# A change to a kernel

A Trainium2 kernel in raw Bass. Each change is traced through the code before it is run; then its result is given, and at the end why.

## The inputs

From the reference program:

~~~python
kernel_name = 'mk_adaln_d2_jaxref_r8_0af8b9'
~~~

The reference program's inputs, by name, type and shape:

~~~text
L0_attn_x: float32 [4, 1024, 128]
L0_attn_qkv_w: float32 [128, 384]
L0_attn_qkv_b: float32 [384]
L0_attn_out_w: float32 [128, 128]
L0_attn_out_b: float32 [128]
L0_attn_proj: float32 [16, 8, 64]
L0_ffn_Wr: float32 [128, 64]
L0_ffn_br: float32 [64]
L0_ffn_Wup: float32 [64, 128, 32]
L0_ffn_bup: float32 [64, 32]
L0_ffn_Wgate: float32 [64, 128, 32]
L0_ffn_bgate: float32 [64, 32]
L0_ffn_Wdown: float32 [64, 32, 128]
L0_ffn_bdown: float32 [64, 128]
L0_c: float32 [4, 128]
L0_wmod: float32 [128, 768]
L1_attn_W_qkv: float32 [384, 128]
L1_attn_W_out: float32 [128, 128]
L1_attn_b_out: float32 [128]
L1_ffn_w_gate: float32 [352, 128]
L1_ffn_w_up: float32 [352, 128]
L1_ffn_w_down: float32 [128, 352]
L1_c: float32 [4, 128]
L1_wmod: float32 [128, 768]
~~~

## The kernel

This version passes the check below. Parts that the changes do not touch are left out, as marked.

~~~python
from contextlib import ExitStack
import concourse.bass as bass
from concourse import mybir
F32 = mybir.dt.float32
F16 = mybir.dt.float16
BF16 = mybir.dt.bfloat16
U32 = mybir.dt.uint32
ALU = mybir.AluOpType
ACT = mybir.ActivationFunctionType
AX = mybir.AxisListType
ds = bass.ds
P = 128
NB = 4
L = 1024
T = NB * L
ST = 512
NC = L // P
WS = 64.0
NH, HD, MF = 16, 8, 64
E, HH = 64, 32
GS, NG = 64, T // 64
BUDGET = NG * 16
EBLK = E * HH // P
FS = 32768.0
LN_EPS = 1e-5
FIRST = 1
# ... lines 27 to 30 left out
    def __init__(self, eng, sem, turn=None, per=0, first=0):
        self.eng, self.sem, self.turn, self.per, self.n, self.first = eng, sem, turn, per, 0, first
# ... lines 33 to 39 left out
def split_mm(nc, out, w_hi, w_lo, x_hi, x_lo, start=True, stop=True):
    nc.tensor.matmul(out, w_hi, x_hi, start=start, stop=False)
    nc.tensor.matmul(out, w_lo, x_hi, start=False, stop=False)
    return nc.tensor.matmul(out, w_hi, x_lo, start=False, stop=stop)
# ... lines 44 to 49 left out
    step(nc.vector.tensor_reduce(sc, blocks(src), AX.X, ALU.max, apply_absolute_value=True))
# ... lines 51 to 64 left out
def program(nc, x, qkv_w, qkv_b, out_w, out_b, proj, Wr, br, Wup, bup, Wgate, bgate, Wdown, bdown,
            c0, wmod0, W_qkv1, W_out1, b_out1, w_gate, w_up, w_down, c1, wmod1, out):
    hidden = nc.dram_tensor("hidden", (P, T // ST, EBLK, ST), F32, kind="Internal").ap()
# ... lines 68 to 70 left out
    with ctx:
# ... lines 72 to 86 left out
            def sem(name):
                taken.append(stage.enter_context(nc.semaphore(name)))
                return taken[-1]
            stage.callback(clear)
            return sem, stand
        banks = ctx.enter_context(nc.psum_tensor("bank", [P, 8, ST], F32))
        bank = [banks[:, i, :] for i in range(8)]
        XT = sb("XT", [P, T])
        Hhi, Hlo = sb("Hhi", [P, T], F16), sb("Hlo", [P, T], F16)
# ... lines 96 to 111 left out
        RS = sb("RS", [P, T // 2])
        keys = sb("keys", [P, T // 2])
        F2 = sb("F2", [P, T], F16)
        Wu = [sb(f"Wu{j}", [P, E * HH], F16) for j in "hl"]
        Wg = [sb(f"Wg{j}", [P, E * HH], F16) for j in "hl"]
        Wd = sb("Wd", [P, EBLK, P])
        bu, bg = sb("bu", [P, EBLK]), sb("bg", [P, EBLK])
        bd = [sb(f"bd{j}", [P, P], F16) for j in "hl"]
        spread = sb("spread", [P, EBLK, P], F16)
        ones16 = sb("ones16", [P, P], F16)
# ... lines 122 to 125 left out
        def layer_norm_steps(tag, tmp, sem, l, j0, h32=None):
            NJ = 4
            def tb(name, dt=F32):
                return [tmp.enter_context(nc.sbuf_tensor(f"{tag}_{name}{j}", [P, ST], dt)) for j in range(NJ)]
# ... lines 130 to 201 left out
        with ExitStack() as tmp:
            sem, _ = scoped(tmp)
            ln_sem, ln_stand = scoped(tmp)
            def tb(name, shape, dt=F32):
                return tmp.enter_context(nc.sbuf_tensor(name, shape, dt))
# ... lines 207 to 392 left out
        SORTED_RUN = L // 2
# ... lines 394 to 422 left out
        class Router:
            def __init__(self, tag, tmp, sem):
                def tb(name, shape):
                    return tmp.enter_context(nc.sbuf_tensor(f"{tag}_{name}", shape, F32))
# ... lines 427 to 440 left out
            def variance(self, pe, ps, u):
                pe.wait_ge(*self.done(u, "sq"))
                nc.tensor.matmul(ps, mean_w[:], self.sq[:], start=True, stop=True).then_inc(self.s["var"], 1)
            def logits(self, pe, ps, s, u):
                pe.wait_ge(*self.done(u, "lo"))
                for k in range(4):
                    tk = slice(s * ST + k * P, s * ST + k * P + P)
                    m = split_mm(nc, ps[:, k * E:(k + 1) * E], Hhi[:, tk], Hlo[:, tk], Wrs[0][:], Wrs[1][:])
                m.then_inc(self.s["r"], 1)
            def scores_back(self, pe, ps, u):
                pe.wait_ge(*self.done(u, "pr"))
                for k in range(2):
                    t = nc.tensor.transpose(ps[:, k * P:(k + 1) * P],
                                            self.pr[:, 2 * k:2 * k + 2, :].rearrange("p c e -> p (c e)"), ident[:])
                t.then_inc(self.s["t"], 1)
# ... lines 456 to 460 left out
            def inverse_root(self, act, ps, u):
                if u > 0:
                    act.wait_ge(*self.done(u - 1, "xn"))
                act.wait_ge(*self.done(u, "var"))
                nc.scalar.activation(self.rs[:], ps, ACT.Ln, bias=eps_ln[:]).then_inc(self.s["ln"], 1)
                act.wait_ge(*self.done(u, "ln"))
                nc.scalar.activation(self.rs[:], self.rs[:], ACT.Exp, scale=-0.5).then_inc(self.s["rs"], 1)
# ... lines 468 to 492 left out
                nc.vector.tensor_tensor(Hlo[:, own], self.hf[:], Hhi[:, own], ALU.subtract).then_inc(self.s["lo"], 1)
            def less_maximum(self, dve, ps, u):
                step = Chain(dve, self.s["dve"], u, 4, FIRST)
                lg = self.pr
                if u > 0:
                    dve.wait_ge(*self.done(u - 1, "t"))
                dve.wait_ge(*self.done(u, "r"))
                step(nc.vector.scalar_tensor_tensor(
                    lg[:], ps[:, 0:4 * E].rearrange("p (c e) -> p c e", e=E), 1.0 / WS,
                    brb[:].unsqueeze(1).to_broadcast([P, 4, E]), ALU.mult, ALU.add))
                step(nc.vector.tensor_reduce(self.mx[:], lg[:], AX.X, ALU.max))
                nc.vector.tensor_tensor(lg[:], lg[:], self.mx[:].unsqueeze(2).to_broadcast([P, 4, E]),
                                        ALU.subtract).then_inc(self.s["lg"], 1)
# ... lines 506 to 513 left out
            def take_scores(self, dve, ps, s, u):
                dve.wait_ge(*self.done(u, "t"))
                nc.vector.tensor_copy(RS[:, s * 256:(s + 1) * 256], ps[:, 0:256]).then_inc(self.s["td"], 1)
        def causal_attention():
            NCH, NU = T // P, T // ST
            with ExitStack() as tmp:
                sem, stand = scoped(tmp)
                def tb(name, shape):
                    return tmp.enter_context(nc.sbuf_tensor("att_" + name, shape, F32))
# ... lines 523 to 540 left out
                rt = Router("att_rt", tmp, sem)
# ... lines 542 to 554 left out
                with nc.Block() as block:
# ... lines 556 to 561 left out
                    def _(pe):
                        def project(s):
                            cols = slice(s * ST, (s + 1) * ST)
# ... lines 565 to 614 left out
                        def state(t):
                            pe.wait_ge(*keys_out(t + 1))
                            pe.wait_ge(s_["vd"], FIRST + t // 4 + 1)
                            for h in range(NH):
                                half, p = h % 2, h // 2
# ... lines 620 to 653 left out
                        def chunk(t):
# ... lines 655 to 668 left out
                            if ph == 3:
                                if s + 1 < NU:
                                    pe.wait_ge(s_["vd"], FIRST + s + 2)
                                if s > 0:
                                    pe.wait_ge(*rt.logits_taken(s - 1))
# ... lines 674 to 720 left out
                    def _(act):
                        def projected(s):
                            if s > 1:
                                act.wait_ge(s_["kt"], FIRST + 2 * (4 * s - 4))
                            for i, dst in enumerate((q, k)):
                                act.wait_ge(s_["qk"], FIRST + 2 * s + i + 1)
                                nc.scalar.activation(dst[s % 2][:], psX[i], ACT.Identity, bias=bqk[:, i:i + 1],
                                                     scale=1.0 / WS).then_inc(s_["qke"], 1)
# ... lines 729 to 754 left out
                        def gated(s):
                            act.wait_ge(s_["Y"], FIRST + s + 1)
                            act.wait_ge(s_["xu"], FIRST + s)
                            nc.scalar.activation(yt[:], psM, ACT.Identity, bias=ga_bo[:, 0, s // 2:s // 2 + 1],
                                                 scale=mod[:, 0, 2, s // 2:s // 2 + 1]).then_inc(s_["yd"], 1)
# ... lines 760 to 795 left out
                    def _(dve):
                        def values(s):
# ... lines 798 to 802 left out
                            nc.vector.scalar_tensor_tensor(
                                v1[:, s % 2, :, :, 0:HD], psM.rearrange("p (c h e) -> p c h e", h=NH, e=HD), 1.0 / WS,
                                bv[:].rearrange("p (h e) -> p h e", e=HD).unsqueeze(1).to_broadcast([P, 4, NH, HD]),
                                ALU.mult, ALU.add).then_inc(s_["vd"], 1)
# ... lines 807 to 813 left out
                        def state(t):
                            dve.wait_ge(s_["S"], states(t) + 1)
                            dve.wait_ge(*chunks_out(t))
                            if t % NC == 0:
                                ins = nc.vector.tensor_copy(Ss[t % 2][:], psM[:, 256:ST])
                            else:
                                dve.wait_ge(s_["Sv"], states(t))
                                ins = nc.vector.tensor_tensor(Ss[t % 2][:], Ss[(t - 1) % 2][:], psM[:, 256:ST], ALU.add)
                            ins.then_inc(s_["Sv"], 1)
                        def divide(t):
# ... lines 824 to 826 left out
                            nc.vector.tensor_scalar(den[:], res[:, :, HD], 1e-6, None, ALU.add).then_inc(s_["den"], 1)
# ... lines 828 to 833 left out
                        def add_x(s):
                            cols = slice(s * ST, (s + 1) * ST)
                            dve.wait_ge(s_["yd"], FIRST + s + 1)
                            nc.vector.tensor_tensor(XT[:, cols], XT[:, cols], yt[:], ALU.add).then_inc(s_["xu"], 1)
# ... lines 838 to 852 left out
                        def chunk(t):
# ... lines 854 to 874 left out
                            if ph == 2:
                                if s + 1 < NU:
                                    values(s + 1)
                                if s > 0:
                                    rt.less_maximum(dve, psM, s - 1)
                            if ph == 3 and s > 0:
                                rt.take_scores(dve, psX[0], s - 1, s - 1)
                        values(0)
                        for t in range(NCH):
                            chunk(t)
                        divide(NCH - 1)
                        add_x(NU - 1)
        def route():
            ITEMS = T // ST * EBLK
            SHIFTS = (27, 23, 19, 15, 11, 7, 3, 0)
# ... lines 890 to 914 stand in the diff
                same_half = tb("same_half", [P, P], F16)
# ... lines 916 to 946 stand in the diff
                        a, z = slice(0, E), slice(E, P)
                        step(nc.gpsimd.memset(first_half[a, z], 1.0))
                        for h, o in ((a, z), (z, a)):
                            step(nc.gpsimd.memset(same_half[h, h], 1.0))
                            step(nc.gpsimd.memset(below[h, h], 1.0))
                            step(nc.gpsimd.affine_select(out=below[h, h], in_=below[h, h], compare_op=ALU.is_gt,
                                                         fill=0.0, base=0, pattern=[[1, E]], channel_multiplier=-1))
                            step(nc.gpsimd.memset(swap[h, o], 1.0))
                            step(nc.gpsimd.affine_select(out=swap[h, o], in_=swap[h, o], compare_op=ALU.is_equal,
                                                         fill=0.0, base=0, pattern=[[-1, E]], channel_multiplier=1))
                            step(nc.gpsimd.memset(same_e[h, :], 1.0))
                            step(nc.gpsimd.affine_select(out=same_e[h, :], in_=same_e[h, :], compare_op=ALU.is_equal,
# ... lines 959 to 1035 stand in the diff
                        for r in range(ROUNDS):
                            pe.wait_ge(s_cnt, FIRST + r + 1)
                            nc.tensor.matmul(bank[0][:, 0:16], ones16[:], cnt[:], start=True,
                                             stop=True).then_inc(s_tot, 1)
                            n = (r + 1) * IN_ROUNDS // ROUNDS - r * IN_ROUNDS // ROUNDS
# ... lines 1041 to 1078 stand in the diff
                            dve.wait_ge(s_pc, FIRST + N_MASKS)
                            nc.vector.tensor_scalar(bits[:, r, :], kk[:], float(1 << shift), None, ALU.mult)
                        for i in range(len(SORT_LOCAL)):
                            sort_local(dve, last, s_sort, FIRST, pads, (rt.done(0, "td"),), i, i + 1)
                            products(1)
                        dve.wait_ge(s_sort, FIRST + len(SORT_LOCAL))
                        cur, at = key[0], 0
                        def exchange(size, flip, cols=slice(0, W)):
                            nonlocal cur, at
                            at = 1 - at
                            step(compare_exchange(key[at][:, cols], cur[:, cols], size, flip))
                            cur = key[at]
                        for size, flip in MERGE:
                            exchange(size, flip, slice(2 * SORTED_RUN, W))
                            products(2)
                        assert at == 0
                        exchange(W, True)
                        products(2)
                        for size, _ in MERGE:
                            exchange(size, False)
                            if size > 2:
                                products(2)
                        assert at == 1
                        nc.vector.drain().then_inc(s_top, 1)
                        products(BY_DVE - made_n)
                        dve.wait_ge(s_sw, FIRST + 32)
                        nc.vector.tensor_tensor(key[0][0:E, :], key[1][0:E, :], other[0:E, ::-1], ALU.max)
                        step(nc.vector.tensor_tensor(key[0][E:P, :], key[1][E:P, :], other[E:P, ::-1], ALU.min))
                        cur, at = key[0], 0
                        m = W
                        while m > GS:
# ... lines 1110 to 1171 stand in the diff
                sem, stand = scoped(tmp)
                def tb(name, n, shape=[P, ST]):
                    return [tmp.enter_context(nc.sbuf_tensor(f"ex_{name}{j}", shape, F32)) for j in range(n)]
                pg, hh = tb("pg", 4, [P, 2, ST]), tb("hh", 4)
                rec, y = tb("rec", 2), tb("y", 1)[0]
                sq, rs, xn, hf = (tb(n, 1)[0] for n in ("sq", "rs", "xn", "hf"))
                psW, psY, psD = bank[0:4], bank[4:6], bank[6]
                psC, psV = bank[7], bank[6]
                s_W, s_hh, s_dn = ([sem(f"ex_{n}{j}") for j in range(4)] for n in ("W", "hh", "dn"))
                s_pg = [sem(f"ex_pg{i}") for i in range(4)]
                s_D, s_dd, s_rec, s_y, s_x = (sem("ex_" + n) for n in ("D", "dd", "rec", "y", "x"))
                s_cen, s_sq, s_var, s_ln, s_rs, s_xn, s_h, s_hi, s_lo = (
                    sem("ex_" + n) for n in ("cen", "sq", "var", "ln", "rs", "xn", "h", "hi", "lo"))
                def upto(eng, s, n):
                    if not isinstance(n, int) or n > 0:
                        eng.wait_ge(s, FIRST + n)
# ... lines 1188 to 1194 left out
                with nc.Block() as block:
                    @block.sync
                    def _(sp):
# ... lines 1198 to 1200 left out
                        def buffer_used(t, i):
                            for k in (2 * i, 2 * i + 1):
                                sp.wait_ge(s_hh[k % 4], FIRST + t * 4 + k // 4 + 1)
# ... lines 1204 to 1216 left out
                    def _(pe):
# ... lines 1218 to 1222 left out
                        def variance(t):
                            upto(pe, s_sq, t + 1)
                            nc.tensor.matmul(psV[:, :], mean_w[:], sq[:], start=True, stop=True).then_inc(s_var, 1)
                        def tile(t, j, b, before):
                            cols = ds(t * ST, ST)
                            for k in range(EBLK + AHEAD):
# ... lines 1229 to 1241 left out
                                if k >= AHEAD:
                                    n = k - AHEAD
                                    upto(pe, s_hh[n % 4], t * 4 + n // 4 + 1)
                                    nc.tensor.matmul(psY[j][:, :], Wd[:, n, :], hh[n % 4][:], start=False,
                                                     stop=n == EBLK - 1).then_inc(s_dn[n % 4], 1)
# ... lines 1247 to 1255 left out
                    def _(act):
                        def normal(t, b):
# ... lines 1258 to 1260 left out
                            nc.scalar.activation(rs[:], psV[:, :], ACT.Ln, bias=eps_ln[:]).then_inc(s_ln, 1)
                            upto(act, s_ln, t + 1)
                            nc.scalar.activation(rs[:], rs[:], ACT.Exp, scale=-0.5).then_inc(s_rs, 1)
                            upto(act, s_xn, t + 1)
                            act.nop(nofuse=True)
                            nc.scalar.activation(Hhi[:, ds(t * ST, ST)], xn[:], ACT.Identity,
                                                 bias=mod[:, 1, 0, ds(b, 1)],
                                                 scale=mod[:, 1, 1, ds(b, 1)]).then_inc(s_hi, 1)
# ... lines 1269 to 1275 left out
                    def _(dve):
                        def normalise(t, b):
# ... lines 1278 to 1282 left out
                            nc.vector.tensor_scalar(hf[:], xn[:], mod[:, 1, 1, ds(b, 1)], mod[:, 1, 0, ds(b, 1)],
                                                    ALU.mult, ALU.add).then_inc(s_h, 1)
                        def h_low(t):
                            own = ds(t * ST, ST)
                            upto(dve, s_hi, t + 1)
                            upto(dve, s_h, t + 1)
                            nc.vector.tensor_tensor(Hlo[:, own], hf[:], Hhi[:, own], ALU.subtract).then_inc(s_lo, 1)
                        def tile(t, j, b, before):
                            cols = ds(t * ST, ST)
                            for k in range(EBLK):
# ... lines 1293 to 1303 left out
                                if k in (2, 4, 6, 8):
                                    part = slice((k // 2 - 1) * P, k // 2 * P)
                                    upto(dve, s_dd, t + 1)
                                    nc.vector.reciprocal(rec[1][:, part], rec[0][:, part]).then_inc(s_rec, 1)
# ... lines 1308 to 1315 left out
                            nc.vector.scalar_tensor_tensor(XT[:, cols], y[:], mod[:, 0, 5, ds(b, 1)],
                                                           XT[:, cols], ALU.mult, ALU.add).then_inc(s_x, 1)
# ... lines 1318 to 1320 left out
        def linear_attention():
            EPS = 1e-6
            NT, CH = T // ST, ST // P
            with ExitStack() as tmp:
                sem, stand = scoped(tmp)
                def tb(name, shape):
                    return tmp.enter_context(nc.sbuf_tensor("la_" + name, shape, F32))
# ... lines 1328 to 1332 left out
                at, atT, ot = ([tb(f"{n}{j}", [P, ST]) for j in range(2)] for n in ("at", "atT", "ot"))
# ... lines 1334 to 1336 left out
                s_nd, s_dn, s_rd, s_at, s_t, s_tc, s_o, s_ot, s_x = (
                    sem("la_" + n) for n in ("nd", "dn", "rd", "at", "t", "tc", "o", "ot", "x"))
                def upto(eng, s, n):
                    if n > 0:
                        eng.wait_ge(s, FIRST + n)
                stand()
                psQ, psKV, psA = bank[0:2], bank[2:6], bank[6]
                with nc.Block() as block:
# ... lines 1345 to 1349 left out
                    def _(pe):
                        pe.wait_ge(s_one, FIRST + 4)
                        with pe.Fori(0, NB) as b:
                            for c in range(NC + 2):
# ... lines 1354 to 1360 left out
                                if c in (1, 5):
                                    j = c // 4
                                    cols = ds(b * L + j * ST, ST)
                                    pe.wait_ge(s_qd[j], FIRST + b)
                                    split_mm(nc, psQ[j][:, :], W1[0][:, 0:P], W1[1][:, 0:P], Hhi[:, cols],
                                             Hlo[:, cols]).then_inc(s_q[j], 1)
# ... lines 1367 to 1400 left out
                with nc.Block() as block:
# ... lines 1402 to 1434 left out
                    def _(act):
                        for t in range(NT + 1):
# ... lines 1437 to 1440 left out
                            if t > 0:
# ... lines 1442 to 1444 left out
                                nc.scalar.activation(ot[n % 2][:], psO[n % 2][:, :], ACT.Identity,
                                                     bias=ga_bo[:, 1, b:b + 1],
                                                     scale=mod[:, 1, 2, b:b + 1]).then_inc(s_ot, 1)
                    @block.vector
                    def _(dve):
                        for t in range(NT + 2):
# ... lines 1451 to 1463 left out
                            if t > 1:
                                own = slice((t - 2) * ST, (t - 1) * ST)
                                upto(dve, s_ot, t - 1)
                                nc.vector.tensor_tensor(XT[:, own], XT[:, own], ot[t % 2][:], ALU.add).then_inc(s_x, 1)
        def fp4_network():
            CH = ST // P
            NT = T // ST
            with ExitStack() as tmp:
                sem, stand = scoped(tmp)
                def tb(name, shape, dt=F32):
                    return tmp.enter_context(nc.sbuf_tensor("ff_" + name, shape, dt))
# ... lines 1475 to 1483 left out
                psG, psU = (bank[2], bank[4]), (bank[3], bank[5])
# ... lines 1485 to 1499 left out
                with nc.Block() as block:
                    @block.tensor
                    def _(pe):
# ... lines 1503 to 1520 left out
                        def hidden_back(t):
                            upto(pe, s_hq, t + 1)
                            for k, n in enumerate(NBLK):
                                upto(pe, s_e3, t * 3 + k)
                                for c in range(CH):
                                    at = c * I_FF + k * P
# ... lines 1527 to 1711 left out
~~~

## The check

Each version is built for the chip and then run in the instruction-level simulator with its race detector on. The run must end, and the outputs must be finite and agree with the reference within bounds. A version can fail by a data race, a semaphore race, a deadlock, NaN or inf, wrong values, a read of memory that it has not written, or a refusal by the build. The simulator fills memory that was never written with NaN and refuses most reads of bytes that still belong to an earlier tile.

## Change 1, to the kernel above

~~~diff
--- before.py
+++ after.py
@@ -890,25 +890,27 @@
             ROUNDS = len(SHIFTS)
             AT_SWAP = len(SORT_LOCAL) + 2 * len(MERGE) + 2 * len(MERGE)
             BY_DVE = AT_SWAP + 10
-            IN_ROUNDS = 12
+            IN_ROUNDS, AHEAD = 12, 9
+            NU_, NGT, NM = 9, 6, 4
             W = T // 2
             with ExitStack() as tmp:
                 sem, stand = scoped(tmp)
                 def tb(name, shape, dt=F32):
                     return tmp.enter_context(nc.sbuf_tensor("so_" + name, shape, dt))
                 other = tb("other", [P, W])
-                G, gmin = tb("G", [P, 32]), tb("gmin", [P, 32])
+                gmin = tb("gmin", [P, 32])
                 kk, th = tb("kk", [P, 16]), tb("th", [P, 16])
-                lo = tb("lo", [P, 1])
                 bits = tb("bits", [P, 8, 16], U32)
                 cmp_, cnt = tb("cmp", [P, 16, 32], BF16), tb("cnt", [P, 16], F16)
                 ok = tb("ok", [P, 16])
                 key = [keys, tb("key1", [P, W])]
                 gt, eq, sel = tb("gt", [P, 32], F16), tb("eq", [P, 32], F16), tb("sel", [P, 32], F16)
-                K, h01, ne = tb("K", [P, 1]), tb("h01", [P, 1]), tb("ne", [P, 1])
-                cum, pre, gm = tb("cum", [P, 32]), tb("pre", [P, 32]), tb("gm", [P, 32])
+                h01, ne, lo_s, cum = tb("h01", [P, 1]), tb("ne", [P, 1]), tb("lo", [P, 1]), tb("cum", [P, 32])
                 zero32 = tb("zero32", [P, 32])
-                vh, vo, v = tb("vh", [P, 1]), tb("vo", [P, 1]), tb("v", [P, 1])
+                vv, v = tb("vv", [P, 2]), tb("v", [P, 1])
+                above_v = tb("above_v", [P, W])
+                scr = bank[7]
+                G, lo, pre, gm, chosen = (scr[:, 32 * i:32 * i + n] for i, n in enumerate((32, 1, 32, 32, 32)))
                 cg, cg16, need = tb("cg", [P, 1]), tb("cg16", [P, 1], F16), tb("need", [P, 1])
                 ends, nd = tb("ends", [P, 16], F16), tb("nd", [P, 16])
                 below = tb("below", [P, P], F16)
@@ -916,31 +918,34 @@
                 first_half = tb("first_half", [P, P], F16)
                 same_e = tb("same_e", [P, P], F16)
                 swap = tb("swap", [P, P], F16)
-                u = [tb(f"u{i}", [P, ST]) for i in range(4)]
-                g = [tb(f"g{q}", [P, ST]) for q in range(2)]
-                made = [tb(f"made{i}", [P, ST]) for i in range(4)]
-                psU, psG = bank[4:6], bank[6:8]
-                s_U, s_G, s_u, s_g, s_made = ([sem(f"so_{n}{q}") for q in range(2)] for n in ("U", "G", "u", "g", "made"))
-                s_store = [sem(f"so_store{i}") for i in range(4)]
+                u = [tb(f"u{i}", [P, ST]) for i in range(NU_)]
+                g = [tb(f"g{i}", [P, ST]) for i in range(NGT)]
+                made = [tb(f"made{i}", [P, ST]) for i in range(NM)]
+                psU, psG = bank[1:4], bank[4:7]
+                s_U, s_G, s_u, s_g, s_made = (sem(f"so_{n}") for n in ("U", "G", "u", "g", "made"))
+                s_store = [sem(f"so_store{i}") for i in range(NM)]
                 fhi, flo = tb("fhi", [P, W], F16), tb("flo", [P, W], F16)
                 s_pc, s_dve, s_top = sem("so_pc"), sem("so_dve"), sem("so_top")
                 s_sw, s_cnt, s_tot = sem("so_sw"), sem("so_cnt"), sem("so_tot")
                 s_eq, s_pe, s_sel, s_ne = (sem("so_" + n) for n in ("eq", "pe", "sel", "ne"))
-                s_vh, s_vo, s_cg, s_cgt, s_ends, s_ofs, s_f, s_f2 = (
-                    sem("so_" + n) for n in ("vh", "vo", "cg", "cgt", "ends", "ofs", "f", "f2"))
-                N_MASKS = 23
+                s_fd, s_vh, s_vo, s_cg, s_cgt, s_ends, s_ofs, s_f, s_f2 = (
+                    sem("so_" + n) for n in ("fd", "vh", "vo", "cg", "cgt", "ends", "ofs", "f", "f2"))
+                N_MASKS = 22
                 last, LAST = NB - 1, T // ST - 1
                 rt = Router("so_rt", tmp, sem)
                 pads = [tb(f"pad{i}", [P, SORTED_RUN]) for i in range(2)]
                 s_sort = sem("so_sort")
-                def gates_copied(m):
-                    return max(0, m // 2 - (BY_DVE - m % 2 + 1) // 2)
+                def gate_taken(eng, m):
+                    if m >= BY_DVE:
+                        eng.wait_ge(s_g, FIRST + m - BY_DVE + 1)
+                    elif m >= 0:
+                        eng.wait_ge(s_made, FIRST + m + 1)
                 stand(dma=s_store)
                 with nc.allow_low_precision("counts up to 2048, exact in float16"), nc.Block() as block:
                     @block.gpsimd
                     def _(pool):
                         step = Chain(pool, s_pc, first=FIRST)
-                        for m in (below, same_half, first_half, same_e, swap, zero32, lo):
+                        for m in (below, same_half, first_half, same_e, swap, zero32):
                             step(nc.gpsimd.memset(m[:], 0.0))
                         step(nc.gpsimd.iota(kk[:], pattern=[[1, 16]], base=0, channel_multiplier=0,
                                             allow_small_or_imprecise_dtypes=True))
@@ -959,77 +964,79 @@
                                                          fill=0.0, base=0, pattern=[[0, 2], [-1, E]],
                                                          channel_multiplier=1))
                         assert step.n == N_MASKS
+                        pool.wait_ge(s_cnt, FIRST + 1)
                         for m in range(BY_DVE, ITEMS):
-                            q = m % 2
-                            pool.wait_ge(s_g[q], FIRST + gates_copied(m) + 1)
-                            pool.wait_ge(s_store[m % 4], 16 + 16 * (m // 4))
-                            nc.gpsimd.tensor_tensor(made[m % 4][:], u[m % 4][:], g[q][:],
-                                                    ALU.mult).then_inc(s_made[q], 1)
+                            pool.wait_ge(s_g, FIRST + m - BY_DVE + 1)
+                            pool.wait_ge(s_store[m % NM], 16 + 16 * (m // NM))
+                            nc.gpsimd.tensor_tensor(made[m % NM][:], u[m % NU_][:], g[(m - BY_DVE) % NGT][:],
+                                                    ALU.mult).then_inc(s_made, 1)
                     @block.scalar
                     def _(act):
                         rt.square(act, bank[0], 0)
-                        rt.inverse_root(act, bank[1], 0)
+                        rt.inverse_root(act, bank[7], 0)
                         rt.h_high(act, LAST, 0)
                         rt.exponent(act, 0)
                         for m in range(ITEMS):
-                            q, k = m % 2, m % EBLK
-                            act.wait_ge(s_U[q], FIRST + m // 2 + 1)
-                            if m > 3:
-                                act.wait_ge(s_made[q], FIRST + m // 2 - 1)
-                            nc.scalar.activation(u[m % 4][:], psU[q][:, :], ACT.Silu, bias=bu[:, k:k + 1],
-                                                 scale=1.0 / WS).then_inc(s_u[q], 1)
-                            if m >= BY_DVE:
-                                act.wait_ge(s_G[q], FIRST + m // 2 + 1)
-                                act.wait_ge(s_made[q], FIRST + m // 2)
-                                act.wait_ge(s_u[q], FIRST + m // 2 + 1)
-                                nc.scalar.activation(g[q][:], psG[q][:, :], ACT.Identity,
-                                                     bias=bg[:, k:k + 1]).then_inc(s_g[q], 1)
+                            k, n = m % EBLK, m - BY_DVE
+                            act.wait_ge(s_U, FIRST + m + 1)
+                            if m >= NU_:
+                                act.wait_ge(s_made, FIRST + m - NU_ + 1)
+                            nc.scalar.activation(u[m % NU_][:], psU[m % 3][:, :], ACT.Silu, bias=bu[:, k:k + 1],
+                                                 scale=1.0 / WS).then_inc(s_u, 1)
+                            if n >= 0:
+                                act.wait_ge(s_G, FIRST + m + 1)
+                                act.wait_ge(s_u, FIRST + m + 1)
+                                if n >= NGT:
+                                    act.wait_ge(s_made, FIRST + m - NGT + 1)
+                                nc.scalar.activation(g[n % NGT][:], psG[m % 3][:, :], ACT.Identity,
+                                                     bias=bg[:, k:k + 1]).then_inc(s_g, 1)
+                            if n == 24:
+                                act.wait_ge(s_vh, FIRST + 1)
+                                act.dma_start(vv[0:E, 1:2], vv[E:P, 0:1]).then_inc(s_vo, 16)
+                                act.dma_start(vv[E:P, 1:2], vv[0:E, 0:1]).then_inc(s_vo, 16)
+                        for i in range(2):
+                            cols = slice(i * W // 2, (i + 1) * W // 2)
+                            act.wait_ge(s_fd, FIRST + i + 1)
+                            nc.scalar.activation(fhi[:, cols], other[:, cols], ACT.Identity, scale=FS).then_inc(s_f, 1)
                     @block.sync
                     def _(sp):
                         def store(first, last):
                             for m in range(first, last):
-                                sp.wait_ge(s_made[m % 2], FIRST + m // 2 + 1)
-                                sp.dma_start(hidden[:, m // EBLK, m % EBLK, :], made[m % 4][:]).then_inc(s_store[m % 4], 16)
+                                sp.wait_ge(s_made, FIRST + m + 1)
+                                sp.dma_start(hidden[:, m // EBLK, m % EBLK, :], made[m % NM][:]).then_inc(s_store[m % NM], 16)
                         store(0, AT_SWAP)
                         sp.wait_ge(s_top, FIRST + 1)
                         sp.dma_start(other[0:E, :], key[1][E:P, :]).then_inc(s_sw, 16)
                         sp.dma_start(other[E:P, :], key[1][0:E, :]).then_inc(s_sw, 16)
-                        store(AT_SWAP, BY_DVE + IN_ROUNDS)
-                        sp.wait_ge(s_vh, FIRST + 1)
-                        sp.dma_start(vo[0:E, :], vh[E:P, :]).then_inc(s_vo, 16)
-                        sp.dma_start(vo[E:P, :], vh[0:E, :]).then_inc(s_vo, 16)
-                        store(BY_DVE + IN_ROUNDS, BY_DVE + IN_ROUNDS + 9)
-                        for part, src in ((0, fhi), (1, flo)):
-                            sp.wait_ge(s_f, FIRST + part + 1)
+                        store(AT_SWAP, ITEMS)
+                        for part, src, n in ((0, fhi, 2), (1, flo, 4)):
+                            sp.wait_ge(s_f, FIRST + n)
                             for half in range(2):
                                 dst = F2[E * part:E * part + E, :].rearrange("p (c a t) -> p c a t", a=2, t=P)
                                 sp.dma_start(dst[:, :, half, :], src[E * half:E * half + E, :].rearrange(
                                     "p (c t) -> p c t", t=P)).then_inc(s_f2, 16)
-                        store(BY_DVE + IN_ROUNDS + 9, ITEMS)
                         sp.wait_ge(s_f2, FIRST + 64)
-                        for i in range(4):
-                            sp.wait_ge(s_store[i], 16 + 16 * (T // ST * EBLK // 4))
+                        for i in range(NM):
+                            sp.wait_ge(s_store[i], 16 + 16 * (ITEMS // NM))
                     @block.tensor
                     def _(pe):
                         rt.centre(pe, bank[0], LAST, 0)
-                        rt.variance(pe, bank[1], 0)
+                        rt.variance(pe, bank[7], 0)
                         def up_and_gate(first, last):
                             for m in range(first, last):
-                                q, tile, k = m % 2, m // EBLK, m % EBLK
+                                tile, k = m // EBLK, m % EBLK
                                 cols, w = slice(tile * ST, tile * ST + ST), slice(k * P, k * P + P)
-                                pe.wait_ge(s_u[q], FIRST + m // 2)
-                                split_mm(nc, psU[q][:, :], Wu[0][:, w], Wu[1][:, w], Hhi[:, cols],
-                                         Hlo[:, cols]).then_inc(s_U[q], 1)
-                                if m - 2 < BY_DVE:
-                                    pe.wait_ge(s_made[q], FIRST + m // 2)
-                                else:
-                                    pe.wait_ge(s_g[q], FIRST + gates_copied(m))
-                                split_mm(nc, psG[q][:, :], Wg[0][:, w], Wg[1][:, w], Hhi[:, cols],
-                                         Hlo[:, cols]).then_inc(s_G[q], 1)
+                                if m > 2:
+                                    pe.wait_ge(s_u, FIRST + m - 2)
+                                split_mm(nc, psU[m % 3][:, :], Wu[0][:, w], Wu[1][:, w], Hhi[:, cols],
+                                         Hlo[:, cols]).then_inc(s_U, 1)
+                                gate_taken(pe, m - 3)
+                                split_mm(nc, psG[m % 3][:, :], Wg[0][:, w], Wg[1][:, w], Hhi[:, cols],
+                                         Hlo[:, cols]).then_inc(s_G, 1)
                         up_and_gate(0, 2)
-                        rt.logits(pe, bank[2], LAST, 0)
-                        rt.scores_back(pe, bank[3], 0)
-                        at = BY_DVE
+                        rt.logits(pe, bank[7], LAST, 0)
+                        rt.scores_back(pe, bank[0], 0)
+                        at = BY_DVE + AHEAD
                         up_and_gate(2, at)
                         pe.wait_ge(s_pc, FIRST + N_MASKS)
                         pe.wait_ge(*rt.done(0, "td"))
@@ -1041,38 +1048,38 @@
                             up_and_gate(at, at + n)
                             at += n
                         pe.wait_ge(s_eq, FIRST + 1)
-                        nc.tensor.matmul(bank[1][:, 0:32], ones16[:], gt[:], start=True, stop=True)
-                        nc.tensor.matmul(bank[1][:, 32:64], below[:], eq[:], start=True, stop=True)
-                        nc.tensor.matmul(bank[1][:, 64:96], same_half[:], eq[:], start=True, stop=True)
-                        nc.tensor.matmul(bank[1][:, 96:128], first_half[:], eq[:], start=True, stop=True).then_inc(s_pe, 1)
-                        up_and_gate(at, at + 2)
+                        nc.tensor.matmul(bank[0][:, 0:32], ones16[:], gt[:], start=True, stop=True)
+                        nc.tensor.matmul(bank[0][:, 32:64], first_half[:], eq[:], start=True, stop=True)
+                        nc.tensor.matmul(bank[0][:, 64:96], below[:], eq[:], start=True, stop=True)
+                        nc.tensor.matmul(bank[0][:, 96:128], same_half[:], eq[:], start=True, stop=True).then_inc(s_pe, 1)
+                        up_and_gate(at, at + 1)
                         pe.wait_ge(s_sel, FIRST + 1)
-                        nc.tensor.matmul(bank[2][:, 0:32], same_e[:], sel[:], start=True, stop=True).then_inc(s_ne, 1)
-                        up_and_gate(at + 2, at + 5)
+                        nc.tensor.matmul(bank[0][:, 128:160], same_e[:], sel[:], start=True, stop=True).then_inc(s_ne, 1)
+                        up_and_gate(at + 1, at + 4)
                         pe.wait_ge(s_cg, FIRST + 1)
-                        nc.tensor.matmul(bank[3][:, 0:1], same_e[:], cg16[:], start=True, stop=True).then_inc(s_cgt, 1)
-                        up_and_gate(at + 5, at + 7)
+                        nc.tensor.matmul(bank[0][:, 160:161], same_e[:], cg16[:], start=True, stop=True).then_inc(s_cgt, 1)
+                        up_and_gate(at + 4, at + 7)
                         pe.wait_ge(s_ends, FIRST + 1)
-                        nc.tensor.matmul(bank[0][:, 0:16], swap[:], ends[:], start=True, stop=True).then_inc(s_ofs, 1)
+                        nc.tensor.matmul(bank[0][:, 176:192], swap[:], ends[:], start=True, stop=True).then_inc(s_ofs, 1)
                         up_and_gate(at + 7, ITEMS)
                     @block.vector
                     def _(dve):
                         rt.take_centred(dve, bank[0], 0)
                         rt.normalise(dve, LAST, 0)
                         rt.h_low(dve, LAST, 0)
-                        rt.less_maximum(dve, bank[2], 0)
+                        rt.less_maximum(dve, bank[7], 0)
                         rt.divide_by_sum(dve, 0)
-                        rt.take_scores(dve, bank[3], LAST, 0)
+                        rt.take_scores(dve, bank[0], LAST, 0)
                         made_n = 0
                         def products(n):
                             nonlocal made_n
                             for m in range(made_n, made_n + n):
-                                q, k = m % 2, m % EBLK
-                                dve.wait_ge(s_G[q], FIRST + m // 2 + 1)
-                                dve.wait_ge(s_u[q], FIRST + m // 2 + 1)
-                                dve.wait_ge(s_store[m % 4], 16 + 16 * (m // 4))
-                                nc.vector.scalar_tensor_tensor(made[m % 4][:], psG[q][:, :], bg[:, k:k + 1],
-                                                               u[m % 4][:], ALU.add, ALU.mult).then_inc(s_made[q], 1)
+                                k = m % EBLK
+                                dve.wait_ge(s_G, FIRST + m + 1)
+                                dve.wait_ge(s_u, FIRST + m + 1)
+                                dve.wait_ge(s_store[m % NM], 16 + 16 * (m // NM))
+                                nc.vector.scalar_tensor_tensor(made[m % NM][:], psG[m % 3][:, :], bg[:, k:k + 1],
+                                                               u[m % NU_][:], ALU.add, ALU.mult).then_inc(s_made, 1)
                             made_n += n
                         step = Chain(dve, s_dve, first=FIRST)
                         for r, shift in enumerate(SHIFTS):
@@ -1110,62 +1117,67 @@
                             exchange(m, False)
                             m //= 2
                         groups = cur[:].rearrange("p (g k) -> p g k", k=GS)
-                        step(nc.vector.tensor_reduce(G[:], groups, AX.X, ALU.add))
+                        step(nc.vector.memset(lo, 0.0))
+                        step(nc.vector.tensor_reduce(G, groups, AX.X, ALU.add))
                         step(nc.vector.tensor_reduce(gmin[:], groups, AX.X, ALU.min))
                         dve.wait_ge(s_pc, FIRST + N_MASKS)
                         for r in range(ROUNDS):
-                            step(nc.vector.tensor_tensor(th[:].bitcast(U32), lo[:].bitcast(U32).to_broadcast([P, 16]),
+                            step(nc.vector.tensor_tensor(th[:].bitcast(U32), lo.bitcast(U32).to_broadcast([P, 16]),
                                                          bits[:, r, :], ALU.bitwise_or))
-                            step(nc.vector.tensor_tensor(cmp_[:], G[:].unsqueeze(1).to_broadcast([P, 16, 32]),
+                            step(nc.vector.tensor_tensor(cmp_[:], G.unsqueeze(1).to_broadcast([P, 16, 32]),
                                                          th[:].unsqueeze(2).to_broadcast([P, 16, 32]), ALU.is_ge))
                             nc.vector.tensor_reduce(cnt[:], cmp_[:], AX.X, ALU.add).then_inc(s_cnt, 1)
                             dve.wait_ge(s_tot, FIRST + r + 1)
                             step(nc.vector.scalar_tensor_tensor(ok[:], bank[0][:, 0:16], float(BUDGET), th[:],
                                                                 ALU.is_ge, ALU.mult))
-                            step(nc.vector.tensor_reduce(lo[:], ok[:], AX.X, ALU.max))
-                        step(nc.vector.tensor_scalar(gt[:], G[:], lo[:], None, ALU.is_gt))
-                        nc.vector.tensor_scalar(eq[:], G[:], lo[:], None, ALU.is_equal).then_inc(s_eq, 1)
+                            step(nc.vector.tensor_reduce(lo if r < ROUNDS - 1 else lo_s[:], ok[:], AX.X, ALU.max))
+                        nc.vector.tensor_scalar(gt[:], G, lo_s[:], None, ALU.is_gt)
+                        nc.vector.tensor_scalar(eq[:], G, lo_s[:], None, ALU.is_equal).then_inc(s_eq, 1)
                         dve.wait_ge(s_eq, FIRST + 1)
                         dve.wait_ge(s_pe, FIRST + 1)
-                        step(nc.vector.tensor_reduce(K[:], bank[1][:, 0:32], AX.X, ALU.add))
-                        step(nc.vector.tensor_scalar(K[:], K[:], -1.0, float(BUDGET), ALU.mult, ALU.add))
-                        step(nc.vector.tensor_reduce(h01[:], bank[1][:, 96:128], AX.X, ALU.add))
-                        step(nc.vector.tensor_tensor_scan(cum[:], bank[1][:, 64:96], zero32[:], 0.0, ALU.add, ALU.add))
-                        step(nc.vector.tensor_tensor(cum[:], cum[:], bank[1][:, 64:96], ALU.subtract))
-                        step(nc.vector.scalar_tensor_tensor(pre[:], bank[1][:, 32:64], h01[:], cum[:], ALU.add, ALU.add))
-                        step(nc.vector.scalar_tensor_tensor(pre[:], pre[:], K[:], eq[:], ALU.is_lt, ALU.mult))
-                        nc.vector.tensor_tensor(sel[:], pre[:], gt[:], ALU.add).then_inc(s_sel, 1)
-                        dve.wait_ge(s_sel, FIRST + 1)
-                        step(nc.vector.tensor_scalar(gm[:], sel[:], -2.0, 2.0, ALU.mult, ALU.add))
-                        step(nc.vector.tensor_tensor(gm[:], gm[:], gmin[:], ALU.max))
-                        nc.vector.tensor_reduce(vh[:], gm[:], AX.X, ALU.min).then_inc(s_vh, 1)
+                        step(nc.vector.tensor_reduce(h01[:], bank[0][:, 0:64], AX.X, ALU.add))
+                        step(nc.vector.tensor_tensor_scan(cum[:], bank[0][:, 96:128], zero32[:], 0.0, ALU.add, ALU.add))
+                        step(nc.vector.tensor_tensor(cum[:], cum[:], bank[0][:, 96:128], ALU.subtract))
+                        step(nc.vector.scalar_tensor_tensor(pre, bank[0][:, 64:96], h01[:], cum[:], ALU.add, ALU.add))
+                        step(nc.vector.scalar_tensor_tensor(pre, pre, float(BUDGET), eq[:], ALU.is_lt, ALU.mult))
+                        nc.vector.tensor_tensor(sel[:], pre, gt[:], ALU.add).then_inc(s_sel, 1)
+                        step(nc.vector.tensor_tensor(chosen, pre, gt[:], ALU.add))
+                        step(nc.vector.scalar_tensor_tensor(gm, chosen, 0.0, gmin[:], ALU.is_equal, ALU.max))
+                        nc.vector.tensor_reduce(vv[:, 0:1], gm, AX.X, ALU.min).then_inc(s_vh, 1)
                         dve.wait_ge(s_ne, FIRST + 1)
-                        step(nc.vector.tensor_reduce(ne[:], bank[2][:, 0:32], AX.X, ALU.add))
+                        step(nc.vector.tensor_reduce(ne[:], bank[0][:, 128:160], AX.X, ALU.add))
                         dve.wait_ge(s_vh, FIRST + 1)
                         dve.wait_ge(s_vo, FIRST + 32)
-                        step(nc.vector.tensor_tensor(v[:], vh[:], vo[:], ALU.min))
+                        step(nc.vector.tensor_reduce(v[:], vv[:], AX.X, ALU.min))
                         step(nc.vector.tensor_scalar(key[0][:], RS[:], v[:], None, ALU.is_gt, ALU.add, accum_out=cg[:]))
-                        nc.vector.tensor_copy(cg16[:], cg[:]).then_inc(s_cg, 1)
+                        nc.vector.tensor_reduce(cg16[:], cg[:], AX.X, ALU.max).then_inc(s_cg, 1)
                         step(nc.vector.tensor_scalar(key[1][:], RS[:], v[:], None, ALU.is_equal))
                         dve.wait_ge(s_cgt, FIRST + 1)
-                        step(nc.vector.scalar_tensor_tensor(need[:], ne[:], float(GS), bank[3][:, 0:1], ALU.mult,
+                        step(nc.vector.scalar_tensor_tensor(need[:], ne[:], float(GS), bank[0][:, 160:161], ALU.mult,
                                                             ALU.subtract))
                         step(nc.vector.tensor_tensor_scan(other[:], key[1][:], key[1][:], 0.0, ALU.add, ALU.max))
                         run = other[:].rearrange("p (c t) -> p c t", t=P)
-                        nc.vector.tensor_copy(ends[:], run[:, :, P - 1]).then_inc(s_ends, 1)
+                        nc.vector.tensor_reduce(ends[:], run[:, :, P - 1:P], AX.X, ALU.max).then_inc(s_ends, 1)
+                        nc.vector.scalar_tensor_tensor(above_v[:], RS[:], v[:], RS[:], ALU.is_gt, ALU.mult)
                         dve.wait_ge(s_ofs, FIRST + 1)
-                        step(nc.vector.tensor_copy(nd[E:P, :], bank[0][E:P, 0:16]))
-                        step(nc.vector.tensor_copy(nd[0:E, 1:16], bank[0][0:E, 0:15]))
-                        step(nc.vector.memset(nd[0:E, 0:1], 0.0))
-                        step(nc.vector.tensor_scalar(nd[:], nd[:], -1.0, need[:], ALU.mult, ALU.add))
-                        step(nc.vector.tensor_tensor(run, run, nd[:].unsqueeze(2).to_broadcast([P, 16, P]), ALU.is_le))
-                        step(nc.vector.tensor_tensor(other[:], other[:], key[1][:], ALU.mult))
-                        step(nc.vector.tensor_tensor(other[:], other[:], key[0][:], ALU.add))
-                        step(nc.vector.tensor_tensor(other[:], other[:], RS[:], ALU.mult))
-                        nc.vector.tensor_scalar(fhi[:], other[:], FS, None, ALU.mult).then_inc(s_f, 1)
-                        dve.wait_ge(s_f, FIRST + 1)
-                        nc.vector.scalar_tensor_tensor(flo[:], other[:], FS, fhi[:], ALU.mult,
-                                                       ALU.subtract).then_inc(s_f, 1)
+                        nc.vector.tensor_scalar(nd[E:P, :], bank[0][E:P, 176:192], -1.0, need[E:P, :], ALU.mult, ALU.add)
+                        nc.vector.tensor_scalar(nd[0:E, 1:16], bank[0][0:E, 176:191], -1.0, need[0:E, :], ALU.mult, ALU.add)
+                        step(nc.vector.tensor_scalar(nd[0:E, 0:1], need[0:E, :], 1.0, None, ALU.mult))
+                        for half in range(2):
+                            cols = slice(half * W // 2, (half + 1) * W // 2)
+                            for c in range(8 * half, 8 * half + 8):
+                                own = slice(c * P, (c + 1) * P)
+                                ins = nc.vector.scalar_tensor_tensor(other[:, own], other[:, own], nd[:, c:c + 1],
+                                                                     key[1][:, own], ALU.is_le, ALU.mult)
+                            step(ins)
+                            step(nc.vector.scalar_tensor_tensor(other[:, cols], other[:, cols], v[:], above_v[:, cols],
+                                                                ALU.mult, ALU.add))
+                            nc.vector.drain().then_inc(s_fd, 1)
+                        for half in range(2):
+                            cols = slice(half * W // 2, (half + 1) * W // 2)
+                            dve.wait_ge(s_f, FIRST + half + 1)
+                            nc.vector.scalar_tensor_tensor(flo[:, cols], other[:, cols], FS, fhi[:, cols], ALU.mult,
+                                                           ALU.subtract).then_inc(s_f, 1)
         def experts():
             NT, AHEAD = T // ST, 2
             with ExitStack() as tmp:
~~~

### Trace

1. Hunks in order.
   - Buffers: `lo`, `G`, `pre`, `gm` move into `scr = bank[7]`, beside a new `chosen`. `vv` and `above_v` are new, and `K` goes. Nine `u`, six `g` and four `made` slots.
   - PSUM and semaphores: `psU` is banks 1-3 and `psG` is banks 4-6. `s_U, s_G, s_u, s_g, s_made` become single semaphores, `s_fd` is new, `N_MASKS` is 22.
   - gpsimd: the `lo` memset goes, and `s_cnt` is waited on before the products.
   - scalar: new slot waits, the two `vv` DMAs at `n == 24`, and two `fhi` activations that increment `s_f`.
   - sync: one long store, then F2 DMAs after `s_f` reaches FIRST+2 and FIRST+4.
   - tensor: router banks 7 and 0, lookahead `AHEAD = 9`, small matmuls packed in bank 0.
   - vector: new selection algebra, halves of `other`, `s_fd`, and two `flo` operations that also increment `s_f`.

2. Masks. The list loses `lo`, so 23 becomes 22. `lo` is now zeroed by `step(nc.vector.memset(lo, 0.0))`, before round 0 reads it. The write is fp32, a 4-byte dtype, which the Trainium skill's PSUM page requires of VectorE writes.

3. Does any DVE instruction take two PSUM tensors? That page says the second would read as zeros. `cmp_` takes G (bank 7) and `th` (SBUF). `pre` takes bank 0 and `cum`, then `pre` and `eq`. `chosen` takes `pre` and `gt`; `gm` takes `chosen` and `gmin`. Each has one PSUM tensor.

4. PSUM rings. For m=3, PE waits `s_u` >= FIRST+1 (item 0 copied) before bank 1. `gate_taken(pe, 0)` waits `s_made` >= FIRST+1 before bank 4. For m=BY_DVE+3, `gate_taken` waits `s_g` >= FIRST+1, which is n=0 copied. Each count names the old occupant.

5. SBUF rings. `u[m % 9]` at m=9 waits `s_made` >= FIRST+1. `g` at n=6 waits `s_made` >= FIRST+BY_DVE+1, which is Pool's first product. `made` keeps its `s_store` wait, 16+16*(m//4). These are right.

6. `s_made` is incremented by DVE and then Pool. Can Pool's first increment overtake DVE's last? Pool waits `s_cnt` >= FIRST+1, and that increment comes from a DVE instruction after `products(BY_DVE - made_n)`. VectorE is strict FIFO, so the counts are ordered.

7. Does the lookahead deadlock? Before round 0, PE runs through m=BY_DVE+8, needing `s_u` for BY_DVE+5 and `s_g` for n=5. ACT provides both without any Pool product. It stalls only at n=6, on Pool, which waits for `s_cnt`. DVE raises that without `s_tot`. There is no cycle.

8. Does ACT's wait at `n == 24` deadlock? After the rounds `at` is BY_DVE+9+12 = BY_DVE+21. PE issues item at, then after `s_sel` items at+1 to at+3, the last being BY_DVE+24. Only then does it wait `s_cg`. ACT therefore receives item n=24. `s_vh` needs only `s_pe` and DVE work, so the DMAs go out and `s_vo` reaches FIRST+32. The margin is zero items, but it holds. The size of BY_DVE depends on unprinted SORT_LOCAL and MERGE; the unchanged product schedule gives no sign that item n=24 is missing.

9. Bank 0 collisions. The columns 128:160 matmul waits `s_sel`, after DVE's stepped reads of 0:128. Column 160 waits `s_cg`, after the `ne` step. Columns 176:192 wait `s_ends`, after the `need` step. Bank 7 after the router belongs to DVE alone. Every small matmul is a single group with start and stop, so cleared written-bits lose nothing.

10. Algebra. Old test: below + h01 + cum < BUDGET - sum(gt). New `h01` reduces columns 0:64, that is sum(gt) plus the first_half part, against BUDGET: equal. Unchosen groups now get 1 rather than 2 before the min; scores are softmax values, so 1 still serves as a ceiling. `other*v + above_v` equals RS at the chosen ties and above the threshold. `nd` is -offset + need, as before.

11. `gt` has lost its step. PE waits `s_eq`, carried by the following DVE instruction; VectorE's FIFO covers it. The unincremented `nd` and `above_v` writes likewise precede stepped instructions.

12. Space. `u` grows by 10 KiB, `g` by 8 and `above_v` by 8, about 26 KiB per partition. The printed large buffers come to roughly 165-175 KiB against about 208 usable; unseen tensors prevent a total.

13. The `s_f` hunk. ACT does, for i=0 and 1: `act.wait_ge(s_fd, FIRST + i + 1)`, then the `fhi` half with `.then_inc(s_f, 1)`. DVE does, for half=0 and 1: `dve.wait_ge(s_f, FIRST + half + 1)`, then the `flo` half with `.then_inc(s_f, 1)`. Removed was an arrangement in which DVE alone made both increments.
   - ACT A0 takes `s_f` from 1 to 2. DVE's half=0 wait (>= 2) opens, and `flo` half 0, D0, runs.
   - What orders A1 (second `fhi` half) before D0's increment? DVE's waits before D0 are only `s_f` >= 2, and A0 alone meets that. DVE raises `s_fd` to FIRST+2 before D0, which permits A1 but does not make DVE wait for it.
   - So the value 3 can come from A1 or from D0.

14. The consequences. DVE's half=1 wait is `s_f` >= 3. With A0 and D0 counted, it opens on DVE's own increment while A1 may be unfinished, and `flo[:, 1024:2048]` then reads `fhi` there. SP's `sp.wait_ge(s_f, FIRST + 2)` is also 3, and can release the DMA of `fhi` before its second half exists. Does another line close this? SP has no other wait on ACT here, and DVE has none between D0 and D1. Nothing closes it. The final FIRST+4 wait needs all four increments and is sound.

15. Timing could still deliver right values: A1 may start while D0 starts, both being about 1024 elements per lane. That does not order the increments. The primary defect is the ambiguous increment at value 3; the data race on `fhi` follows from the same wait.

16. Weighing. The rings, the lookahead and the `n == 24` handshake hold. The mixed ACT and DVE increments of `s_f`, with DVE's and SP's waits at FIRST+2 satisfiable by either, are an unordered pair on every schedule. A semaphore race is expected as the first report, with a data race on `fhi` as the alternative name.

Verdict before the run: it fails with a semaphore race (chance of passing: 8 in 100).

### Result

The version failed with a semaphore race.

~~~text
SemaphoreRace: SP (I-7477) waits for semaphore $208 so_f >= 3, which can be met by Activation (I-7212) (incremented it to 2), Activation (I-7214) (incremented it to 3) and also by Activation (I-7212) (incremented it to 2), DVE (I-9353) (incremented it to 4): on hardware the wait may pass after either.
~~~

## Trying a fix

Steps 13 and 14 found it. I-7212 and I-7214 are ACT's two `fhi` increments; I-9353 is DVE's `flo` half 0. SP's wait for `so_f` >= 3 is `FIRST + 2`, which either second increment meets. DVE's half 1 wait has the same ambiguity. A separate count for `flo` cures both and keeps the halves overlapped.

~~~diff
--- before.py
+++ after.py
@@ -929,6 +929,6 @@
                 s_sw, s_cnt, s_tot = sem("so_sw"), sem("so_cnt"), sem("so_tot")
                 s_eq, s_pe, s_sel, s_ne = (sem("so_" + n) for n in ("eq", "pe", "sel", "ne"))
-                s_fd, s_vh, s_vo, s_cg, s_cgt, s_ends, s_ofs, s_f, s_f2 = (
-                    sem("so_" + n) for n in ("fd", "vh", "vo", "cg", "cgt", "ends", "ofs", "f", "f2"))
+                s_fd, s_vh, s_vo, s_cg, s_cgt, s_ends, s_ofs, s_f, s_fl, s_f2 = (
+                    sem("so_" + n) for n in ("fd", "vh", "vo", "cg", "cgt", "ends", "ofs", "f", "fl", "f2"))
                 N_MASKS = 22
                 last, LAST = NB - 1, T // ST - 1
@@ -1010,6 +1010,6 @@
                         sp.dma_start(other[E:P, :], key[1][0:E, :]).then_inc(s_sw, 16)
                         store(AT_SWAP, ITEMS)
-                        for part, src, n in ((0, fhi, 2), (1, flo, 4)):
-                            sp.wait_ge(s_f, FIRST + n)
+                        for part, src, full in ((0, fhi, s_f), (1, flo, s_fl)):
+                            sp.wait_ge(full, FIRST + 2)
                             for half in range(2):
                                 dst = F2[E * part:E * part + E, :].rearrange("p (c a t) -> p c a t", a=2, t=P)
@@ -1178,5 +1178,5 @@
                             dve.wait_ge(s_f, FIRST + half + 1)
                             nc.vector.scalar_tensor_tensor(flo[:, cols], other[:, cols], FS, fhi[:, cols], ALU.mult,
-                                                           ALU.subtract).then_inc(s_f, 1)
+                                                           ALU.subtract).then_inc(s_fl, 1)
         def experts():
             NT, AHEAD = T // ST, 2
~~~

Only ACT now raises `s_f`, in queue order, so its value 3 means both `fhi` halves are written. Only DVE raises `s_fl`, and its value 3 means both `flo` halves are. No wait forms a new cycle. One semaphore is added, while the change merged ten into five. `s_made` still has two raising engines, ordered by `s_cnt`. The remaining risk is a second fault in the large change that the race report hid, perhaps in the selection values. Chance of passing: 85 in 100.

The patched version passed the check.

The run confirms that a count of its own for `flo` removes the race, and the check found no second fault; the patched version was not run on a chip. The patch cures the fault, since `s_f` and `s_fl` now have one raising engine each. It adds no further wait and gives up nothing of the change but one more semaphore. The split into `s_f` and `s_fl` was tested only as a whole. It rests on left-out lines, those behind `sem` and `stand`, to bring `s_fl` to `FIRST` like the other semaphores; that the run ended with `sp.wait_ge(full, FIRST + 2)` met agrees with this.

## Why change 1 failed

The rule, from the message, is that a wait must not be satisfiable by different, unordered increments. Before the change DVE alone raised `s_f`, waiting for the `fhi` increment before the `flo` operation.

A chip could be harmed. By the code, if D0 finishes before A1, SP may send an unfinished `fhi` to `F2`, and D1 may read it. Whether the timing ever falls so was not run.

The trace in hindsight. The forecast before the run of change 1 was right, and steps 13 and 14 decided it. One side figure is off: step 12, "roughly 165-175 KiB". The printed large buffers sum to 158 KiB: 84 outside the stage and 74 inside it, pads included. Nothing rested on it. Step 8 rested on the unprinted BY_DVE for `n == 24` being reached, and step 12 on unseen tensors. The patched version, which keeps both, settles these for the simulator, as it does the bank 0 packing and the dropped steps of 9 and 11.

To carry over. When a change lets a second engine increment a semaphore that another already raises, list every set of increments that can reach each waited value. A waited value is safe when every increment that the wait does not count is ordered after the wait, or after the increments that it counts. D0 was ordered after neither SP's wait nor A1.
